# A change to a kernel

A Trainium2 kernel in raw Bass for eight cores. Each change is traced through the code before it is run; then its result is given, and at the end why.

## The inputs

The reference program's inputs, by name, type and shape, before any split over the cores:

~~~text
L0_attn_x: float32 [4, 1024, 128]
L0_attn_wq: float32 [128, 128]
L0_attn_bq: float32 [128]
L0_attn_wk: float32 [128, 128]
L0_attn_bk: float32 [128]
L0_attn_wv: float32 [128, 128]
L0_attn_bv: float32 [128]
L0_attn_wo: float32 [128, 128]
L0_attn_bo: float32 [128]
L0_ffn_W1: float32 [128, 512]
L0_ffn_b1: float32 [512]
L0_ffn_W2: float32 [512, 128]
L0_ffn_b2: float32 [128]
L1_attn_W_Q: float32 [128, 1024]
L1_attn_W_K: float32 [128, 1024]
L1_attn_W_V: float32 [128, 1024]
L1_attn_gn_weight: float32 [128]
L1_attn_gn_bias: float32 [128]
L1_ffn_cn_w1: float32 [128, 128]
L1_ffn_cn_b1: float32 [128]
L1_ffn_cn_w2: float32 [128, 64]
L1_ffn_cn_b2: float32 [64]
L1_ffn_cn_w3: float32 [64, 32]
L1_ffn_cn_b3: float32 [32]
L1_ffn_cn_w4: float32 [32, 1]
L1_ffn_cn_b4: float32 [1]
L1_ffn_gc_w1: float32 [128, 64]
L1_ffn_gc_b1: float32 [64]
L1_ffn_gc_w2: float32 [64, 32]
L1_ffn_gc_b2: float32 [32]
L1_ffn_gc_w3: float32 [32, 1]
L1_ffn_gc_b3: float32 [1]
L1_ffn_adaptive_range: float32 [1]
~~~

## The kernel

This version passes the check below. Parts that the changes do not touch are left out, as marked.

~~~python
from contextlib import ExitStack
import numpy as np
import concourse.bass as bass
from concourse import mybir
F32 = mybir.dt.float32
F32R = mybir.dt.float32r
BF16 = mybir.dt.bfloat16
ALU = mybir.AluOpType
ACT = mybir.ActivationFunctionType
AX = mybir.AxisListType
CORES = 8
BATCHES = 4
BATCH, SEQ, DIM = 1, 1024, 128
TOKENS = BATCH * SEQ
P = 128
N = 512
CPT = N // P
TILES = TOKENS // N
CHUNKS = TOKENS // P
CPB = SEQ // P
OWN = CPB // 2
EPS = 1e-5
START = 1
HEADS, HD = 16, 8
GH = 4
GROUPS = HEADS // GH
SHIFTS = 2
TERMS = 4
ROWS = 2 * TERMS * HD
PAIRS = HEADS // 2
VW = HD + 1
INTER = 512
RHEADS = 8
ROPE_DIM = 64
GAMMA = 0.96875
GN = 16
GW = DIM // GN
BASE_COUPLING = 0.1
CYCLES = 3
class Count:
    def __init__(self, base=0):
        self.base, self.n = base, 0
    def next(self):
        self.n += 1
        return self.base + self.n
def wait_apart(engine, sem, value, passed):
    engine.wait_ge(sem, value)
    engine.sem_inc(passed, 1)
def attend(nc, io, held):
    UQ = N // P
# ... lines 51 to 57 stand in the diff
    OUT_AT, FLIP_AT, SPREAD_AT = 1, 2, 4
    QUERY, KEY = 0, 1
    SIDES = ((KEY, 0), (KEY, 1), (QUERY, 1), (QUERY, 0))
    PLACED = [(i, j) for j in range(GROUPS) for i in range(3)] + [(3, j) for j in range(GROUPS)]
# ... lines 62 to 76 stand in the diff
        identf, attended = held["ident"], held["attended"]
        w, bias = sb("a_w", [P, 5, P]), sb("a_bias", [P, 4])
        early = sb("b_early", [P, 12, N])
        cos, sin = (early[:, 2 * i:2 * i + 2].rearrange("p k n -> p (k n)") for i in range(2))
        xt = sb("a_xt", [P, 2, N])
        ones = sb("a_ones", [1, P])
        cos_part, sin_part = early[:, 4:6], early[:, 6:8]
        turned = early[:, 8:12]
        high, low = sb("a_high", [P, len(SIDES), N], F32R), sb("a_low", [P, len(SIDES), N], F32R)
        place = sb("a_place", [P, 2, 2, GROUPS * P], F32R)
        unit_rows, kept_rows = sb("a_unit_rows", [P, 2]), sb("a_kept_rows", [P, 2])
        q, k_ = sb("b_q", [P, PAIRS, SEQ], F32R), sb("b_k", [P, PAIRS, SEQ], F32R)
        v = sb("b_v", [P, CPB, HEADS, VW])
# ... lines 90 to 96 stand in the diff
        by_token = sb("b_by_token", [P, 2, UQ, GH])
        outs, inverses = sb("b_outs", [P, 2, N]), xt
        x_loaded = [sem(f"a_x_loaded{k}") for k in range(2)]
        angles_loaded = [sem(f"a_angles_loaded{k}") for k in range(2)]
        weights_loaded = [sem(f"a_weights_loaded{z}") for z in range(2)]
        value_weights_loaded, bias_loaded = sem("a_value_weights_loaded"), sem("a_bias_loaded")
        ident_loaded, sums_loaded = sem("a_ident_loaded"), sem("a_sums_loaded")
        cleared, place_ready, rows_ready = sem("a_cleared"), sem("a_place_ready"), sem("a_rows_ready")
        ones_set = sem("a_ones_set")
        projected, angled, turned_ready = sem("a_projected"), sem("a_angled"), sem("a_turned_ready")
        high_ready, low_ready = sem("a_high_ready"), sem("a_low_ready")
        placed, place_read = sem("a_placed"), sem("a_place_read")
        value_done, value_read = sem("a_value_done"), sem("a_value_read")
        consts_loaded = sem("b_consts_loaded")
        w_loaded, w_split = sem("b_w_loaded"), sem("b_w_split")
        shift_loaded = [sem(f"b_shift_loaded{k}") for k in range(2)]
        max_done = sem("b_max_done")
        max_read = sem("b_max_read")
        chain, shift_ready, shift_copied = sem("b_chain"), sem("b_shift_ready"), sem("b_shift_copied")
        misc_done, by_token_ready = sem("b_misc_done"), sem("b_by_token_ready")
        scored, probs_ready, probs_used = sem("b_scored"), sem("b_probs_ready"), sem("b_probs_used")
        out_cleared, out_read = sem("b_out_cleared"), sem("b_out_read")
        attended_ready, inverses_ready = sem("b_attended_ready"), sem("b_inverses_ready")
        block = ctx.enter_context(nc.Block())
        def unit_at(u):
            return u % GROUPS, 1 - u // GROUPS
        def tile_at(m):
# ... lines 124 to 131 stand in the diff
            return 2 * j + h % 2
        def moved(t):
            return 1 + max(at for at, move in enumerate(MOVES) if move[0] == t)
        misc_order = [("turn", 0), ("turn", 1)]
        for u in range(1, UNITS + 1):
            misc_order += [("flip", u - 1), ("spread", u - 1)] + [("turn", u + 1)] * (u + 1 < UNITS)
        def nth(what, u):
            return misc_order.index((what, u)) + 1
        @block.sync
        def _(sp):
            sp.dma_start(w[:, 2:4], io["w0"][:, 2:4]).then_inc(weights_loaded[KEY], 16)
            for k in range(2):
                sp.dma_start(xt[:, k], io["xT"][:, k * N:(k + 1) * N]).then_inc(x_loaded[k], 16)
            sp.dma_start(w[:, 0:2], io["w0"][:, 0:2]).then_inc(weights_loaded[QUERY], 16)
            sp.dma_start(w[:, 4], io["w0"][:, 4]).then_inc(value_weights_loaded, 16)
            sp.dma_start(bv[:], io["bv"][0:1]).then_inc(value_weights_loaded, 16)
            sp.dma_start(held["of_sum"][:], io["of_sum"]).then_inc(sums_loaded, 16)
            def move_shift(u):
                j, half = unit_at(u)
                sp.wait_ge(shift_copied, u + 1)
                for s in range(SHIFTS):
                    for h in range(2):
                        sp.dma_start(q[(1 - h) * ROWS // 2 + s::ROWS, pair_of(j, h), half * N:(half + 1) * N].bitcast(F32),
                                     shift_t[s * GH + h:(s + 1) * GH:2, u % 2]).then_inc(shift_loaded[u % 2], 16)
            move_shift(0)
            sp.dma_start(wqkv[:], io["wqkv"]).then_inc(w_loaded, 16)
            later = [name for name in held if name in io and name not in ("ident", "of_sum")]
            for name in later:
                sp.dma_start(held[name][:], io[name]).then_inc(consts_loaded, 16)
            sp.dma_start(held["residual"][:], io["x"].rearrange("(t c p) d -> p t c d", c=CPT, p=P)).then_inc(consts_loaded, 16)
            for u in range(1, UNITS):
                move_shift(u)
            sp.wait_ge(consts_loaded, (len(later) + 1) * 16)
            for k in range(2):
                sp.wait_ge(shift_loaded[k], UNITS // 2 * SHIFTS * 2 * 16)
        @block.gpsimd
        def _(pool):
            def take_low(i):
                pool.wait_ge(high_ready, i + 1)
                nc.gpsimd.tensor_tensor(low[:, i], turned[:, i], high[:, i].bitcast(F32), ALU.subtract).then_inc(low_ready, 1)
            def divide(u):
                pool.wait_ge(inverses_ready, u + 1)
                nc.gpsimd.tensor_tensor(attended[:, u], outs[:, u % 2], inverses[:, u % 2], ALU.mult).then_inc(attended_ready, 1)
            nc.gpsimd.memset(ones[:], 1.0).then_inc(ones_set, 1)
            nc.gpsimd.memset(place[:].bitcast(F32), 0.0).then_inc(cleared, 1)
            nc.gpsimd.memset(v[:], 1.0).then_inc(ones_set, 1)
            pool.wait_ge(ident_loaded, 16)
            pool.wait_ge(cleared, 1)
            by_head = identf[:].rearrange("p (d g) -> p g d", g=HEADS)
            for z, part, slot in ((KEY, 0, 0), (KEY, 0, 2), (KEY, 1, 1), (KEY, 1, 3), (QUERY, 0, 0), (QUERY, 0, 1), (QUERY, 1, 2), (QUERY, 1, 3)):
                nc.gpsimd.tensor_copy(place[:, z, part].rearrange("p (g r) -> p g r", r=32)[:, :, slot * HD:(slot + 1) * HD],
                                      by_head).then_inc(place_ready, 1)
            for i in range(len(SIDES)):
                take_low(i)
            for u in range(UNITS):
                if u > 0:
                    divide(u - 1)
                if u == 3:
                    pool.wait_ge(w_loaded, 16)
                    nc.gpsimd.tensor_copy(w_high[:], wqkv[:]).then_inc(w_split, 1)
                if u == 4:
                    pool.wait_ge(w_split, 1)
                    nc.gpsimd.tensor_tensor(w_low[:], wqkv[:], w_high[:].bitcast(F32), ALU.subtract).then_inc(w_split, 1)
            divide(UNITS - 1)
        @block.scalar
        def _(act):
            act.dma_start(bias[:], io["bias0"]).then_inc(bias_loaded, 16)
            for k in range(2):
                for t, name in ((cos, "cos0"), (sin, "sin0")):
                    act.dma_start(t[:, k * N:(k + 1) * N], io[name][:, k * N:(k + 1) * N]).then_inc(angles_loaded[k], 16)
                if k == 0:
                    act.dma_start(identf[:], io["ident"]).then_inc(ident_loaded, 16)
            def take_high(i):
                act.wait_ge(turned_ready, i + 1)
                nc.scalar.activation(high[:, i], turned[:, i], ACT.Copy).then_inc(high_ready, 1)
            def read_placed(t, side):
                i, j = PLACED[t]
                z, k = SIDES[i]
                act.wait_ge(placed, t + 1)
                if z == KEY:
                    nc.scalar.activation(k_[:, pair_of(j, side), k * N:(k + 1) * N], score_ps[:, t % BANKS], ACT.Identity,
                                         bias=unit_rows[:, 1 - side:2 - side], scale=kept_rows[:, side:side + 1]).then_inc(place_read, 1)
                else:
                    nc.scalar.activation(q[:, pair_of(j, side), k * N:(k + 1) * N], score_ps[:, t % BANKS], ACT.Copy,
                                         scale=kept_rows[:, side:side + 1]).then_inc(place_read, 1)
            def read_value(k):
                act.wait_ge(value_done, k + 1)
                if k == 0:
                    act.wait_ge(ones_set, 2)
                nc.scalar.activation(v[:, k * CPT:(k + 1) * CPT, :, 0:HD], misc_ps[:].rearrange("p (c h d) -> p c h d", c=CPT, d=HD),
                                     ACT.Copy).then_inc(value_read, 1)
            def read_out(u):
                act.wait_ge(probs_used, (u + 1) * STEPS)
                if u >= 2:
                    act.wait_ge(attended_ready, u - 1)
                nc.scalar.activation(outs[:, u % 2], out_ps[:], ACT.Copy).then_inc(out_read, 1)
            def keep_inverses(u):
                act.wait_ge(misc_done, nth("spread", u))
                if u >= 2:
                    act.wait_ge(attended_ready, u - 1)
                nc.scalar.activation(inverses[:, u % 2], misc_ps[:], ACT.Copy).then_inc(inverses_ready, 1)
            take_high(0)
            take_high(1)
            act.wait_ge(rows_ready, 2)
            read_placed(*MOVES[0])
            take_high(2)
            read_placed(*MOVES[1])
            take_high(3)
            for t, side in MOVES[2:2 * FIRST]:
                read_placed(t, side)
            for what, n in BETWEEN:
                if what == "value":
                    read_value(n)
                else:
                    for side in range(2):
                        read_placed(n, side)
            for u in range(UNITS):
                for kb in range(CPB):
                    for h in range(GH):
                        n = u * STEPS + kb * GH + h
                        act.wait_ge(scored, n + 1)
                        if n >= PROBS:
                            act.wait_ge(probs_used, n - PROBS + 1)
                        nc.scalar.activation(probs[:, n % PROBS], score_ps[:, n % BANKS], ACT.Exp,
                                             scale=float(1.0 / np.sqrt(np.float32(HD)))).then_inc(probs_ready, 1)
                        if u > 0 and (kb, h) == (OUT_AT, 1):
                            read_out(u - 1)
                        if u > 0 and (kb, h) == (SPREAD_AT + 1, 1):
                            keep_inverses(u - 1)
            read_out(UNITS - 1)
            keep_inverses(UNITS - 1)
        @block.vector
        def _(dve):
            nc.vector.memset(out_ps[:], 0.0).then_inc(out_cleared, 1)
# ... lines 266 to 272 stand in the diff
                                               in1=cos[:, at], op0=ALU.add, op1=ALU.mult)
                nc.vector.scalar_tensor_tensor(out=sin_part[:, i % 2], in0=other, scalar=bias[:, 2 * z + 1:2 * z + 2],
                                               in1=sin[:, at], op0=ALU.add, op1=ALU.mult).then_inc(angled, 1)
                dve.wait_ge(angled, i + 1)
                nc.vector.tensor_tensor(turned[:, i], cos_part[:, i % 2], sin_part[:, i % 2], ALU.add).then_inc(turned_ready, 1)
                if i == 0:
                    dve.wait_ge(ident_loaded, 16)
                    by_side = identf[:].rearrange("p (g s r) -> p s g r", g=2, s=2)
                    nc.vector.tensor_reduce(unit_rows[:], by_side[:, :, :, 0:SHIFTS], AX.XY, ALU.add).then_inc(rows_ready, 1)
# ... lines 282 to 294 stand in the diff
                if u >= 2:
                    dve.wait_ge(shift_loaded[u % 2], u // 2 * SHIFTS * 2 * 16)
                nc.vector.tensor_copy(shift_t[:, u % 2], misc_ps[0:SHIFTS * GH]).then_inc(shift_copied, 1)
            def invert(u):
                dve.wait_ge(misc_done, nth("flip", u))
                nc.vector.reciprocal(by_token[:, u % 2].rearrange("p q h -> p (q h)"), misc_ps[:, 0:UQ * GH]).then_inc(by_token_ready, 1)
# ... lines 301 to 311 stand in the diff
                    invert(ahead // STEPS - 1)
                    inverted += 1
            copy_shift(UNITS - 1)
            for u in range(inverted, UNITS):
                invert(u)
        @block.tensor
# ... lines 318 to 324 stand in the diff
                    pe.wait_ge(angled, i - 1)
                nc.tensor.matmul(plain, w[:, 2 * z], xt[:, k], start=True, stop=True)
                nc.tensor.matmul(other, w[:, 2 * z + 1], xt[:, k], start=True, stop=True).then_inc(projected, 1)
            def place_rows(t):
                i, j = PLACED[t]
                z = SIDES[i][0]
                pe.wait_ge(low_ready, i + 1)
                if t >= BANKS:
                    pe.wait_ge(place_read, moved(t - BANKS))
                for part, source in enumerate((high, low)):
                    last = nc.tensor.matmul(score_ps[:, t % BANKS], place[:, z, part, j * P:(j + 1) * P], source[:, i],
                                            start=(part == 0), stop=(part == 1))
                last.then_inc(placed, 1)
            def project_values(k):
                if k:
                    pe.wait_ge(value_read, k)
                else:
                    pe.wait_ge(value_weights_loaded, 2 * 16)
                    pe.wait_ge(ones_set, 1)
                nc.tensor.matmul(misc_ps[:], ones[:], bv[:], start=True, stop=False)
                for c in range(CPT):
                    last = nc.tensor.matmul(misc_ps[:, c * P:(c + 1) * P], xt[:, k, c * P:(c + 1) * P], w[:, 4], start=False, stop=(c == CPT - 1))
                last.then_inc(value_done, 1)
            def max_tile(m):
# ... lines 349 to 365 stand in the diff
                if nth(what, u) > 1:
                    pe.wait_ge({"turn": shift_copied, "flip": by_token_ready, "spread": inverses_ready}[before[0]], before[1] + 1)
                else:
                    pe.wait_ge(value_read, 2)
            def turn(u):
                pe.wait_ge(shift_ready, u + 1)
                misc_free("turn", u)
                for qb in range(UQ):
                    last = nc.tensor.transpose(misc_ps[0:SHIFTS * GH, qb * P:(qb + 1) * P],
                                               shift[:, u % 2, qb].rearrange("p s h -> p (s h)").bitcast(F32), identf[:])
                last.then_inc(misc_done, 1)
            def flip_sums(u):
                pe.wait_ge(out_read, u + 1)
                misc_free("flip", u)
                for qb in range(UQ):
                    last = nc.tensor.matmul(misc_ps[:, qb * GH:(qb + 1) * GH], outs[:, u % 2, qb * P:(qb + 1) * P], held["of_sum"][:],
                                            start=True, stop=True)
                last.then_inc(misc_done, 1)
            def spread_inverses(u):
                pe.wait_ge(by_token_ready, u + 1)
                for qb in range(UQ):
                    for h in range(GH):
                        last = nc.tensor.matmul(misc_ps[32 * h:32 * h + 32, qb * P:(qb + 1) * P],
                                                by_token[:, u % 2, qb, h:h + 1].broadcast_to([P, P // GH]), identf[:], start=True, stop=True)
                last.then_inc(misc_done, 1)
            def beside(m):
                if m % STEPS == TURN_AT and 0 < m // STEPS <= UNITS:
                    turn(m // STEPS - 1)
                if m < SCORES:
                    max_tile(m)
            def apply(u, kb):
                if kb == 0:
                    if u > 0:
                        pe.wait_ge(out_read, u)
                    else:
                        pe.wait_ge(out_cleared, 1)
                pe.wait_ge(probs_ready, u * STEPS + (kb + 1) * GH)
                for at, h in enumerate(SCORE_HEADS):
                    n = u * STEPS + kb * GH + at
                    nc.tensor.matmul(out_ps[32 * h:32 * h + VW], v[:, kb, unit_at(u)[0] * GH + h], probs[:, n % PROBS],
                                     start=(kb == 0), stop=(kb == CPB - 1)).then_inc(probs_used, 1)
            for i in range(len(SIDES)):
                project(i)
            pe.wait_ge(place_ready, 2 * TERMS)
            for t in range(FIRST):
                place_rows(t)
            pe.wait_ge(sums_loaded, 16)
            for m in range(LEAD):
                beside(m)
                if m % 2 and m // 2 < len(BETWEEN):
                    what, n = BETWEEN[m // 2]
                    (place_rows if what == "place" else project_values)(n)
            for u in range(UNITS):
                j, half = unit_at(u)
                pe.wait_ge(shift_loaded[u % 2], (u // 2 + 1) * SHIFTS * 2 * 16)
                for kb in range(CPB):
                    for at, h in enumerate(SCORE_HEADS):
                        n = u * STEPS + kb * GH + at
                        if n >= BANKS:
                            pe.wait_ge(probs_ready, n - BANKS + 1)
                        else:
                            pe.wait_ge(place_read, len(MOVES))
                        nc.tensor.matmul(score_ps[:, n % BANKS], k_[rows_of(h), pair_of(j, h), kb * P:(kb + 1) * P],
                                         q[rows_of(h), pair_of(j, h), half * N:(half + 1) * N], start=True, stop=True).then_inc(scored, 1)
                        beside(n + LEAD)
                    if kb > 0:
                        apply(u, kb - 1)
                    elif u > 0:
                        apply(u - 1, CPB - 1)
                    if kb == FLIP_AT and u > 0:
                        flip_sums(u - 1)
                    if kb == SPREAD_AT and u > 0:
                        spread_inverses(u - 1)
            apply(UNITS - 1, CPB - 1)
            flip_sums(UNITS - 1)
            spread_inverses(UNITS - 1)
def norm_stats(dve, y, stats, mean_var, chain, chained, done, passed):
    for c in range(CPT):
        last = dve.bn_stats(stats[:, c], y[:, c])
    last.then_inc(chain, 1)
    wait_apart(dve, chain, chained.next(), passed)
# ... lines 447 to 449 left out
def norm_apply(dve, y, out, deviation, inverse, mean_var, chain, chained, done):
    dve.reciprocal(inverse, deviation).then_inc(chain, 1)
    dve.wait_ge(chain, chained.next())
    for c in range(CPT):
        last = dve.tensor_scalar(out(c), y[:, c:c + 1], mean_var[:, c, 0:1], inverse[:, c:c + 1],
                                 ALU.subtract, ALU.mult)
    last.then_inc(done, 1)
def project_out_and_ffn(nc, held):
    FB = INTER // P
    with ExitStack() as ctx:
        def sb(name, shape, dt=F32):
            return ctx.enter_context(nc.sbuf_tensor(name, shape, dt))
        def sem(name):
            return ctx.enter_context(nc.semaphore(name))
        wo_ps, y_ps, turn1_ps, turn2_ps = (ctx.enter_context(nc.psum_tensor(f"c_{n}", [P, N], F32))
                                           for n in ("wo_ps", "y_ps", "turn1_ps", "turn2_ps"))
        h_ps = ctx.enter_context(nc.psum_tensor("c_h_ps", [P, FB, N], F32))
# ... lines 467 to 473 left out
        x1t, h = sb("c_x1t", [P, 2, N]), sb("c_h", [P, FB, N])
# ... lines 475 to 484 left out
        chain = [sem(f"c_chain{s}") for s in range(2)]
# ... lines 486 to 493 left out
        block = ctx.enter_context(nc.Block())
        def place(t):
            return TILES - 1 - t
        def tile(t):
            return slice(place(t) * N, (place(t) + 1) * N)
# ... lines 499 to 532 left out
        def _(act):
# ... lines 534 to 547 left out
            def step(t, k, first=False, last=False):
# ... lines 549 to 552 left out
                if not first:
# ... lines 554 to 558 left out
                if not first:
# ... lines 560 to 562 left out
            step(0, 0, first=True)
# ... lines 564 to 567 left out
        def _(pe):
# ... lines 569 to 582 left out
            def step(t, k, first=False, last=False):
# ... lines 584 to 598 left out
                if not first:
# ... lines 600 to 603 left out
            step(0, 0, first=True)
# ... lines 605 to 607 left out
        def _(dve):
            def start(s, t, k, nth):
# ... lines 610 to 617 left out
                norm_stats(nc.vector, y, stats[s], mean_var[s], chain[0], Count(nth), stats_ready[s], passed)
            def finish(s, t, k, nth):
# ... lines 620 to 622 left out
                norm_apply(nc.vector, (y1, y2)[s], lambda c: (x1, x2)[s][:, k, c:c + 1], deviation[s][:], inverse[s][:], mean_var[s],
                           chain[1], Count(nth), normed[s])
            def step(t, k, first=False, last=False):
                if not last:
                    start(0, t + 1, 1 - k, 1 if first else 2 * t)
                if not first:
                    start(1, t - 1, 1 - k, 2 * t if last else 2 * t + 1)
                if not last:
                    finish(0, t + 1, 1 - k, 1 if first else 2 * t)
                if not first:
# ... lines 633 to 635 left out
            step(0, 0, first=True)
# ... lines 637 to 639 left out
def retain(nc, held, r, x3, own, context):
    RW = RHEADS * DIM
    HB = N // DIM
    HALVES = RHEADS // HB
    ITEMS = ("a", "q", "k", "fq", "v", "fk", "g")
    BANKS = len(ITEMS)
    PARTS_OF_NORM = ((CPB // 2, CPB // 2), (CPB // 4, CPB // 4), (0, CPB // 4))
    with ExitStack() as ctx:
        def sb(name, shape, dt=F32):
            return ctx.enter_context(nc.sbuf_tensor(name, shape, dt))
        def sem(name):
            return ctx.enter_context(nc.semaphore(name))
        ps = ctx.enter_context(nc.psum_tensor("d_ps", [P, BANKS, HB, DIM], F32))
        out_ps = ctx.enter_context(nc.psum_tensor("d_out_ps", [P, N], F32))
# ... lines 654 to 690 left out
        chain = [sem(f"e_chain{part}") for part in range(len(PARTS_OF_NORM))]
        passed = sem("e_passed")
        block = ctx.enter_context(nc.Block())
        def bank(kind, half):
            return ps[:, (ITEMS.index(kind) * HALVES + half) % BANKS]
# ... lines 696 to 703 left out
        def _(pool):
# ... lines 705 to 721 left out
            def centre(part):
                first, count = PARTS_OF_NORM[part]
                some, its = slice(first, first + count), slice(first * GN, (first + count) * GN)
# ... lines 725 to 729 left out
                nc.gpsimd.tensor_tensor(y[:, some], centred[:, some], gw[:].unsqueeze(1).broadcast_to([P, count, DIM]),
                                        ALU.mult).then_inc(weighted_ready, 1)
# ... lines 732 to 741 left out
        def _(act):
# ... lines 743 to 757 left out
            def chunks_of(part):
                first, count = PARTS_OF_NORM[part]
                return slice(first, first + count), slice(first * GN, (first + count) * GN)
# ... lines 761 to 801 left out
        def _(dve):
            nc.vector.memset(state[:], 0.0).then_inc(state_ready, 1)
            def rope(n, c, z):
                for half in range(HALVES):
# ... lines 806 to 808 left out
                    nc.vector.tensor_tensor(by_cos[:, z, heads(half)], src, angles[0], ALU.mult)
                    nc.vector.tensor_tensor(by_sin[:, z, heads(half)], src, angles[1], ALU.mult).then_inc(roped[z], 1)
            def decay_q(n, k):
                dve.wait_ge(silu_done[0], n + 1)
                nc.vector.tensor_scalar(qd[:], qkv[:, 0, k], decay[:, 0:1], None, ALU.mult).then_inc(qd_ready, 1)
# ... lines 814 to 817 left out
            def linked(part):
                dve.wait_ge(chain[part], chained[part].next())
            def chunks_of(part):
                first, count = PARTS_OF_NORM[part]
                return range(first, first + count), slice(first, first + count), slice(first * GN, (first + count) * GN)
            def mean(part):
                its_chunks, some, its = chunks_of(part)
                dve.wait_ge(out_read, START + CPB - its_chunks[0])
                nc.vector.tensor_reduce(sums[:, its], groups(r[:, some]), AX.X, ALU.add).then_inc(chain[part], 1)
                linked(part)
                nc.vector.tensor_scalar(means[:, its], sums[:, its], 1.0 / GW, None, ALU.mult).then_inc(means_ready, 1)
            def variance(part):
                _, some, its = chunks_of(part)
                dve.wait_ge(squares_ready, part + 1)
                nc.vector.tensor_reduce(squared[:, its], groups(squares[:, some]), AX.X, ALU.add).then_inc(squared_ready, 1)
            def scale_and_add(part):
# ... lines 834 to 836 left out
                nc.vector.reciprocal(inverse[:, its], deviation[:, its]).then_inc(chain[part], 1)
                linked(part)
                dve.wait_ge(weighted_ready, part + 1)
                nc.vector.tensor_tensor(groups(y[:, some]), groups(y[:, some]),
                                        inverse[:, its].unsqueeze(2).broadcast_to([P, count * GN, GW]), ALU.mult).then_inc(chain[part], 1)
                linked(part)
                nc.vector.tensor_tensor(y[:, some], y[:, some], x2b[:, some], ALU.add).then_inc(chain[part], 1)
# ... lines 844 to 846 left out
                last.then_inc(chain[part], 1)
# ... lines 848 to 851 left out
            def apply(part):
                its_chunks, some, _ = chunks_of(part)
                dve.wait_ge(spread_ready, part + 1)
                nc.vector.reciprocal(shrink[:, some], spread[:, some]).then_inc(chain[part], 1)
                linked(part)
                for c in its_chunks:
                    last = nc.vector.tensor_scalar(x3[:, c], y[:, c], mean_var[:, c, 0:1], shrink[:, c:c + 1], ALU.subtract, ALU.mult)
                last.then_inc(x3_ready, 1)
            def pick_own(part):
# ... lines 861 to 864 left out
                nc.vector.tensor_scalar(own[:, mine], evens, pick[:, 0:1], None, ALU.mult).then_inc(chain[part], 1)
                linked(part)
                nc.vector.scalar_tensor_tensor(out=own[:, mine], in0=odds, scalar=pick[:, 1:2], in1=own[:, mine], op0=ALU.mult, op1=ALU.add)
            between = {4: ((mean, 0),), 5: ((variance, 0),), 6: ((mean, 1), (scale_and_add, 0)), 7: ((variance, 1), (apply, 0), (scale_and_add, 1))}
            for c in range(CPB):
                k, ahead = c % 2, c < CPB - 1
                for half in range(HALVES):
                    dve.wait_ge(made["a"], c * HALVES + half + 1)
                    nc.vector.tensor_tensor(am[:, heads(half)], bank("a", half), mask[:].unsqueeze(1).broadcast_to([P, HB, P]),
                                            ALU.mult).then_inc(a_masked, 1)
# ... lines 875 to 879 left out
                for half in range(HALVES if ahead else 0):
# ... lines 881 to 883 left out
                    nc.vector.scalar_tensor_tensor(out=flat, in0=flat, scalar=keep[:, c:c + 1],
                                                   in1=bank("g", half).rearrange("p h v -> p (h v)"),
                                                   op0=ALU.mult, op1=ALU.add).then_inc(state_ready, 1)
# ... lines 887 to 893 left out
        def _(pe):
            def project(n, k, kind):
                for half in range(HALVES):
# ... lines 897 to 899 left out
                    for m, (x, w) in enumerate(terms):
                        last = nc.tensor.matmul(bank(kind, half).rearrange("p h v -> p (h v)"), x[:, k],
                                                w[:, "qkv".index(kind), half * N:(half + 1) * N],
# ... lines 903 to 956 left out
            for part, (first, count) in enumerate(PARTS_OF_NORM):
                pe.wait_ge(x3_ready, part + 1)
                for c in range(first, first + count):
                    prod = nc.tensor.matmul(mean_ps, x3[:, c], token_mean[:], start=(part == 0 and c == first), stop=(first == 0 and c == count - 1))
            prod.then_inc(mean_done, 1)
def couple(nc, held, own, context, out):
    PAIR = OWN // 2
    W = PAIR * P
    LAYERS = 4
    with ExitStack() as ctx:
        def sb(name, shape, dt=F32):
            return ctx.enter_context(nc.sbuf_tensor(name, shape, dt))
        def sem(name):
            return ctx.enter_context(nc.semaphore(name))
        def psum(name, shape):
            return ctx.enter_context(nc.psum_tensor(name, shape, F32))
        uv_ps = psum("f_uv_ps", [P, 2, N])
        l1_ps = [psum(f"f_l1_ps{m}", [P, N]) for m in range(2)]
        l23_ps = [psum(f"f_l23_ps{m}", [P, N]) for m in range(2)]
        l4_ps = psum("f_l4_ps", [P, N])
# ... lines 977 to 1004 left out
        block = ctx.enter_context(nc.Block())
        pair_of = [slice(m * PAIR, (m + 1) * PAIR) for m in range(2)]
        @block.sync
        def _(sp):
            for m in range(2):
                sp.wait_ge(normed_ready, m + 1)
                sp.dma_start(out[m * PAIR:(m + 1) * PAIR].rearrange("c p d -> p c d"), normed[:, pair_of[m]]).then_inc(stored, 16)
            sp.wait_ge(stored, 2 * 16)
        @block.gpsimd
        def _(pool):
            nc.gpsimd.memset(eps[:], EPS).then_inc(eps_set, 1)
            for quarter, (source, turn) in enumerate(((2, 1.0), (3, -1.0), (0, -1.0), (1, 1.0))):
                nc.gpsimd.tensor_scalar(twisted[:, :, quarter * DIM // 4:(quarter + 1) * DIM // 4],
                                        own[:, :, source * DIM // 4:(source + 1) * DIM // 4], turn, None, ALU.mult).then_inc(twisted_ready, 1)
        @block.scalar
        def _(act):
# ... lines 1021 to 1054 left out
            for m in range(2):
                act.wait_ge(stats_ready[m], 1)
                nc.scalar.activation(deviation[:, pair_of[m]], mean_var[:, pair_of[m], 1], ACT.Sqrt, bias=eps[:, 0:1]).then_inc(deviation_ready[m], 1)
        @block.tensor
        def _(pe):
# ... lines 1060 to 1064 left out
            for m in range(2):
                pe.wait_ge(turn_read, m + 1)
                nc.tensor.matmul(l1_ps[m][:, 0:W], w1[:], xt[:, pair_of[m]].rearrange("p c t -> p (c t)"), start=True, stop=True).then_inc(layer_done[m], 1)
# ... lines 1068 to 1101 left out
        def _(dve):
            for m in range(2):
                dve.wait_ge(turned, m + 1)
                nc.vector.tensor_copy(xt[:, pair_of[m]].rearrange("p c t -> p (c t)"), l23_ps[m][:, 0:W]).then_inc(turn_read, 1)
            nc.vector.tensor_scalar(w1_turned[:], w1t[:], sign[:, 0:1], None, ALU.mult)
            nc.vector.tensor_scalar(half_b[:], cb[:, 0:2], 0.5, None, ALU.mult)
            nc.vector.tensor_scalar(ranges[:, 0:1], cb[:, 2:3], 0.3, None, ALU.mult)
            nc.vector.tensor_scalar(ranges[:, 1:2], cb[:, 2:3], 0.7, None, ALU.mult).then_inc(small_ready, 1)
# ... lines 1110 to 1114 left out
            nc.vector.tensor_scalar(base[:], tanh_g[:], ranges[:, 1:2], BASE_COUPLING, ALU.mult, ALU.add).then_inc(base_ready, 1)
            dve.wait_ge(base_ready, 1)
            def turn_on(cycle, m):
                dve.wait_ge(layer_read[m], LAYERS * (cycle + 1))
                if cycle == 0:
                    nc.vector.memset(along[:, 0, m], 1.0)
                    nc.vector.tensor_scalar(across[:, 0, m], tanh_t[:, m], ranges[:, 0:1], base[:, 0:1], ALU.mult, ALU.add).then_inc(turn_chain[m], 1)
                else:
                    nc.vector.tensor_scalar(coupling[:, m], tanh_t[:, m], ranges[:, 0:1], base[:, 0:1], ALU.mult, ALU.add).then_inc(turn_chain[m], 1)
                    dve.wait_ge(turn_chain[m], 3 * cycle - 1)
                    old_along, old_across = along[:, cycle - 1, m], across[:, cycle - 1, m]
                    nc.vector.tensor_tensor(along[:, cycle, m], old_across, coupling[:, m], ALU.mult)
                    nc.vector.tensor_tensor(across[:, cycle, m], old_along, coupling[:, m], ALU.mult).then_inc(turn_chain[m], 1)
# ... lines 1128 to 1131 left out
                if cycle < CYCLES - 1:
# ... lines 1133 to 1135 left out
                    for c in range(PAIR):
                        nc.vector.tensor_scalar(mixed[:, m, c], uv[:, 0, m * PAIR + c], along[:, cycle, m, c:c + 1], None, ALU.mult).then_inc(mix_chain[m], 1)
                    dve.wait_ge(mix_chain[m], (cycle + 1) * PAIR)
                    for c in range(PAIR):
                        last = nc.vector.scalar_tensor_tensor(out=mixed[:, m, c], in0=uv[:, 1, m * PAIR + c], scalar=across[:, cycle, m, c:c + 1],
                                                              in1=mixed[:, m, c], op0=ALU.mult, op1=ALU.add)
                    last.then_inc(mixed_ready[m], 1)
            def finish(m):
                dve.wait_ge(twisted_ready, 4)
                chained = Count()
                chain = final_chain[m]
                for c in range(m * PAIR, (m + 1) * PAIR):
                    nc.vector.tensor_scalar(y[:, c], twisted[:, c], across[:, CYCLES - 1, m, c % PAIR:c % PAIR + 1], None, ALU.mult)
                last = nc.vector.tensor_scalar(step_a[:, m], along[:, CYCLES - 1, m], 1.0, None, ALU.add)
                last.then_inc(chain, 1)
                dve.wait_ge(chain, chained.next())
                for c in range(m * PAIR, (m + 1) * PAIR):
                    last = nc.vector.scalar_tensor_tensor(out=y[:, c], in0=own[:, c], scalar=step_a[:, m, c % PAIR:c % PAIR + 1], in1=y[:, c],
                                                          op0=ALU.mult, op1=ALU.add)
                last.then_inc(chain, 1)
                dve.wait_ge(chain, chained.next())
                for c in range(m * PAIR, (m + 1) * PAIR):
                    last = nc.vector.bn_stats(stats[:, c], y[:, c])
                last.then_inc(chain, 1)
                dve.wait_ge(chain, chained.next())
# ... lines 1161 to 1163 left out
            def apply(m):
                dve.wait_ge(deviation_ready[m], 1)
                nc.vector.reciprocal(inverse[:, pair_of[m]], deviation[:, pair_of[m]]).then_inc(final_chain[m], 1)
                dve.wait_ge(final_chain[m], 4)
                for c in range(m * PAIR, (m + 1) * PAIR):
                    last = nc.vector.tensor_scalar(normed[:, c], y[:, c], mean_var[:, c, 0:1], inverse[:, c:c + 1], ALU.subtract, ALU.mult)
# ... lines 1170 to 1177 left out
def build(nc, io, out):
    with ExitStack() as ctx:
        def sb(name, shape, dt=F32):
            return ctx.enter_context(nc.sbuf_tensor(name, shape, dt))
# ... lines 1182 to 1185 left out
        held["residual"], held["attended"] = sb("held_residual", [P, 2, CPT, P]), sb("held_attended", [P, GROUPS * 2, N])
        held["stored"] = ctx.enter_context(nc.semaphore("out_stored"))
# ... lines 1188 to 1195 left out
def _layout(x, batch, half):
# ... lines 1197 to 1202 left out
    other = _np.arange(DIM).reshape(HEADS, 2, HD // 2)[:, ::-1].reshape(-1)
    wq, wk, wv = a["L0_attn_wq"], a["L0_attn_wk"], a["L0_attn_wv"]
    by_dim = _np.arange(DIM).reshape(HEADS, HD).T.reshape(-1)
    other = other[by_dim]
    arrays["w0"] = _np.stack([wq[by_dim].T, wq[other].T, wk[by_dim].T, wk[other].T, wv.T], 1)
    bq, bk = a["L0_attn_bq"], a["L0_attn_bk"]
    arrays["bias0"] = _np.stack([bq[by_dim], bq[other], bk[by_dim], bk[other]], 1)
# ... lines 1210 to 1216 left out
    by_head = a["L0_attn_wo"].T.reshape(GROUPS, GH, HD, DIM).transpose(1, 2, 0, 3)
    arrays["woT"] = _np.concatenate([by_head, _np.zeros((GH, P // GH - HD, GROUPS, DIM), f)], 1).reshape(P, GROUPS, DIM)
    arrays["of_sum"] = _np.eye(P, dtype=f)[:, HD::P // GH]
# ... lines 1220 to 1271 left out
~~~

## The check

Each version is built for the chip and then run in the instruction-level simulator with its race detector on. The run must end, and the outputs must be finite and agree with the reference within bounds. A version can fail by a data race, a semaphore race, a deadlock, NaN or inf, wrong values, a read of memory that it has not written, or a refusal by the build. The simulator fills memory that was never written with NaN and refuses most reads of bytes that still belong to an earlier tile. The race detector takes semaphore waits and drains, with what follows from them, as order. Queue order serves between TensorE's matmuls and transposes, except in the row-tile case below; on another engine it does not order a compute instruction's write after an earlier compute instruction's read, whatever the distance. It also counts as data races, when nothing orders them, two engines on one PSUM bank and 32-partition quadrant, reads included; two matmuls from different row tiles of one tiling mode into one bank and quadrant; and two Pool instructions in which different Q7 cores both read or both write the same 16 partitions, the cores being counted from each operand's start partition. A wait on an engine's compute instruction covers its earlier compute instructions. Most reads of SBUF or PSUM bytes last written under another tensor's name are refused, padding included.

## Change 1, to the kernel above

~~~diff
--- before.py
+++ after.py
@@ -51,7 +51,7 @@
     UNITS = GROUPS * SEQ // N
     STEPS = GH * CPB
     SCORES = UNITS * STEPS
-    BANKS = 3
+    BANKS, MAX_BANKS = 2, 4
     LEAD = STEPS + 12
     TURN_AT = 6
     PROBS = 12
@@ -62,15 +62,14 @@
     FIRST = 3
     BETWEEN = [("place", 3), ("place", 4), ("place", 5), ("value", 0), ("place", 6), ("place", 7), ("place", 8), ("value", 1)]
     BETWEEN += [("place", t) for t in range(9, len(PLACED))]
-    MOVES = [(t, side) for side in range(2) for t in range(FIRST)]
-    MOVES += [(t, side) for t in range(FIRST, len(PLACED)) for side in range(2)]
-    SCORE_HEADS, MAX_HEADS = (0, 2, 1, 3), (2, 0, 3, 1)
+    MOVES = [(t, side) for t in range(len(PLACED)) for side in range(2)]
+    SCORE_HEADS, MAX_HEADS = (0, 1, 2, 3), (2, 0, 3, 1)
     with ExitStack() as ctx:
         def sb(name, shape, dt=F32):
             return ctx.enter_context(nc.sbuf_tensor(name, shape, dt))
         def sem(name):
             return ctx.enter_context(nc.semaphore(name))
-        max_ps = ctx.enter_context(nc.psum_tensor("b_max_ps", [P, BANKS, N], F32))
+        max_ps = ctx.enter_context(nc.psum_tensor("b_max_ps", [P, MAX_BANKS, N], F32))
         score_ps = ctx.enter_context(nc.psum_tensor("b_score_ps", [P, BANKS, N], F32))
         out_ps = ctx.enter_context(nc.psum_tensor("b_out_ps", [P, N], F32))
         misc_ps = ctx.enter_context(nc.psum_tensor("b_misc_ps", [P, N], F32))
@@ -90,7 +89,7 @@
         wqkv = sb("b_wqkv", io["wqkv"].shape)
         w_high, w_low = held["w_high"], held["w_low"]
         probs = early[:]
-        half_max, full_max = sb("b_half_max", [P, 2, GH, UQ, 2]), sb("b_full_max", [P, GH, UQ])
+        full_max = sb("b_full_max", [P, 2, GH, UQ])
         shift = sb("b_shift", [P, 2, UQ, SHIFTS, GH], F32R)
         shift_t = sb("b_shift_t", [SHIFTS * GH, 2, N])
         bv = shift_t[0:1, 1]
@@ -124,8 +123,8 @@
             u, i = divmod(m, STEPS)
             if u == 0:
                 half, i = divmod(i, STEPS // 2)
-                return u, MAX_HEADS[2 * half + i % 2], i // 4, i // 2 % 2
-            return u, MAX_HEADS[i % GH], i // GH // 2, i // GH % 2
+                return u, MAX_HEADS[2 * half + i // 2 % 2], i // 4, i % 2
+            return u, MAX_HEADS[i // 2 % GH], i // 2 // GH, i % 2
         def rows_of(h):
             return slice(h // 2 * ROWS, h // 2 * ROWS + ROWS)
         def pair_of(j, h):
@@ -266,7 +265,7 @@
             dve.wait_ge(bias_loaded, 16)
             for i, (z, k) in enumerate(SIDES):
                 at = slice(k * N, (k + 1) * N)
-                plain, other = (max_ps[:, 0], max_ps[:, 1]) if i % 2 == 0 else (max_ps[:, 2], misc_ps[:])
+                plain, other = (max_ps[:, i % 2 * 2], max_ps[:, i % 2 * 2 + 1])
                 dve.wait_ge(angles_loaded[k], 2 * 16)
                 dve.wait_ge(projected, i + 1)
                 nc.vector.scalar_tensor_tensor(out=cos_part[:, i % 2], in0=plain, scalar=bias[:, 2 * z:2 * z + 1],
@@ -282,13 +281,10 @@
                     nc.vector.tensor_reduce(kept_rows[:], by_side, AX.XY, ALU.add).then_inc(rows_ready, 1)
             def split(u):
                 part = [shift[:, u % 2, :, s].rearrange("p q h -> p h q") for s in range(SHIFTS)]
-                halves = half_max[:, u % 2]
-                dve.wait_ge(max_read, (u + 1) * STEPS)
-                nc.vector.tensor_tensor(full_max[:], halves[:, :, :, 0], halves[:, :, :, 1], ALU.max).then_inc(chain, 1)
-                dve.wait_ge(chain, 2 * u + 1)
-                nc.vector.tensor_scalar(part[0], full_max[:], -1.0, None, ALU.mult).then_inc(chain, 1)
-                dve.wait_ge(chain, 2 * u + 2)
-                nc.vector.scalar_tensor_tensor(out=part[1], in0=full_max[:], scalar=-1.0, in1=part[0].bitcast(F32),
+                dve.wait_ge(max_read, (u + 1) * STEPS // 2)
+                nc.vector.tensor_scalar(part[0], full_max[:, u % 2], -1.0, None, ALU.mult).then_inc(chain, 1)
+                dve.wait_ge(chain, u + 1)
+                nc.vector.scalar_tensor_tensor(out=part[1], in0=full_max[:, u % 2], scalar=-1.0, in1=part[0].bitcast(F32),
                                                op0=ALU.mult, op1=ALU.subtract).then_inc(shift_ready, 1)
             def copy_shift(u):
                 dve.wait_ge(misc_done, nth("turn", u))
@@ -301,11 +297,13 @@
             inverted = 0
             for m in range(SCORES):
                 u, hh, qb, keys = tile_at(m)
-                dve.wait_ge(max_done, m + 1)
-                nc.vector.tensor_reduce(half_max[:, u % 2, hh, qb, keys:keys + 1], max_ps[:, m % BANKS], AX.X, ALU.max).then_inc(max_read, 1)
+                if keys == 1:
+                    first = (m - 1) % MAX_BANKS
+                    dve.wait_ge(max_done, m + 1)
+                    nc.vector.tensor_reduce(full_max[:, u % 2, hh, qb:qb + 1], max_ps[:, first:first + 2], AX.XY, ALU.max).then_inc(max_read, 1)
                 if m % STEPS == STEPS - 1:
                     split(u)
-                if u > 0 and m % STEPS == TURN_AT - BANKS:
+                if u > 0 and m % STEPS == TURN_AT - MAX_BANKS + 1:
                     copy_shift(u - 1)
                 ahead = m + 1 - LEAD - (FLIP_AT + 1) * GH
                 if ahead >= STEPS and ahead % STEPS == 0:
@@ -318,7 +316,7 @@
         def _(pe):
             def project(i):
                 z, k = SIDES[i]
-                plain, other = (max_ps[:, 0], max_ps[:, 1]) if i % 2 == 0 else (max_ps[:, 2], misc_ps[:])
+                plain, other = (max_ps[:, i % 2 * 2], max_ps[:, i % 2 * 2 + 1])
                 pe.wait_ge(weights_loaded[z], 16)
                 pe.wait_ge(x_loaded[k], 16)
                 if i >= 2:
@@ -349,17 +347,17 @@
                 u, hh, qb, keys = tile_at(m)
                 j, half = unit_at(u)
                 if m == 0:
-                    pe.wait_ge(place_read, FIRST)
+                    pe.wait_ge(place_read, 2 * FIRST - 1)
                 elif m == STEPS // 2:
                     pe.wait_ge(place_read, 2 * FIRST)
                 elif m % STEPS == 0 and u <= GROUPS:
                     pe.wait_ge(place_read, moved(FIRST * (u + 1) - 1) if u < GROUPS else len(MOVES))
-                if m >= BANKS:
-                    pe.wait_ge(max_read, m - BANKS + 1)
+                if m >= MAX_BANKS:
+                    pe.wait_ge(max_read, (m - MAX_BANKS) // 2 + 1)
                 else:
                     pe.wait_ge(angled, len(SIDES))
                 first = half * N + qb * P
-                nc.tensor.matmul(max_ps[:, m % BANKS], q[rows_of(hh), pair_of(j, hh), first:first + P],
+                nc.tensor.matmul(max_ps[:, m % MAX_BANKS], q[rows_of(hh), pair_of(j, hh), first:first + P],
                                  k_[rows_of(hh), pair_of(j, hh), keys * N:(keys + 1) * N], start=True, stop=True).then_inc(max_done, 1)
             def misc_free(what, u):
                 before = misc_order[nth(what, u) - 2]
~~~

### Trace

1. The diff in its order.
 - Constants: `score_ps` goes from 3 banks to 2, and `max_ps` gets `MAX_BANKS = 4`.
 - `MOVES` becomes tile-major. `SCORE_HEADS` becomes (0, 1, 2, 3).
 - `half_max` goes away. `full_max` is [P, 2, GH, UQ].
 - `tile_at` makes the two key halves of one (head, qb) adjacent in m.
 - DVE projection reads and PE `project` use `max_ps` banks 0,1 or 2,3. `misc_ps` leaves the projection.
 - `split` loses its max step, and its `chain` and `max_read` counts change.
 - The DVE loop reduces two banks at odd m. The `copy_shift` trigger is rewritten.
 - `max_tile` gets new `place_read` and `max_read` waits and bank numbers.

2. Space. PSUM in `attend` is 4 + 2 + 1 + 1 = 8 banks of 2 KiB, against 3 + 3 + 1 + 1 before, so the Trainium skill's eight banks (PSUM page) are exactly filled. In SBUF, `half_max` and the old `full_max` (64 and 16 floats) give way to 32 floats, so usage shrinks.

3. `project`. i=0 writes banks 0,1; i=1 writes 2,3; i=2 waits `angled` 1 and writes 0,1; i=3 waits `angled` 2 and writes 2,3. The second `scalar_tensor_tensor` increments `angled` and follows the first, so each wait covers both reads. Before reading, DVE waits `projected` i+1, which the second matmul raises. Max tiles 0 to 3 wait `angled` 4, so every projection read is over before a max tile lands.

4. Placement on two banks. With tile-major `MOVES`, moved(t) = 2t+2. Does `place_rows(2)`, which now waits `place_read` 2, hang? ACT runs high 0, high 1, move (0,0), high 2, move (0,1), high 3, then (1,0), (1,1), (2,0), (2,1). Move (0,0) needs `placed` 1, and `place_rows(0)` needs only low 0, which is available. High 2 feeds low 2, move (0,1) brings `place_read` to 2, and `place_rows(2)` then writes bank 0. No cycle forms. t=3 waits moved(1) = 4, t=4 waits 6, and t=15 waits moved(13) = 28. ACT follows `BETWEEN` in the same order as PE, with both sides per tile, so the counts match.

5. First max tiles. m=0 waits `place_read` 5: moves (0,0), (0,1), (1,0), (1,1), (2,0). Heads 2 and 0 use side 0, that is, key halves t=0,1 and query half 1 from t=2, unit 0's half. All three are in. m=16 turns to heads 3 and 1 and waits 6, which adds (2,1). m=32 waits moved(5) = 12; the `BETWEEN` entries end at m=29, so those tiles have been issued.

6. Coverage by `tile_at`. In unit 0 each half has i = 0..15: keys i%2, head i//2%2, qb i//4. That is 2×2×4 distinct tiles. In later units, i = 0..31 gives keys i%2, head index i//2%4, qb i//8. Pairs (m-1, m) with m odd share head and qb, so one reduction yields that pair's full maximum.

7. The new reduction. m=1 gives first=0, m=3 gives 2, m=5 gives 0; the slice never wraps. The input [P, 2, 512] reduced over XY leaves one value per partition for a [P, 1] output, the same form of output as the old X reduction. VectorE may read PSUM, and a single instruction may span banks by the Trainium skill's advanced details. The wait on `max_done` m+1 covers tile m-1 too, since matmuls finish in program order.

8. Bank reuse. m=4 and m=5 wait `max_read` 1, the reduction of banks 0,1. m=6 and m=7 wait 2. m=255 waits 251//2+1 = 126, which covers pair 125 (tiles 250, 251), the last user of banks 2,3. PE writes the other two banks while DVE reads, and two row tiles never meet in one bank without that wait.

9. `split`. At m = 32u+31 the increments total 16(u+1), equal to `(u + 1) * STEPS // 2`. `chain` now rises once per unit and the wait is u+1. Both same-engine reads are therefore fenced.

10. Does unit u+2 overwrite `full_max[:, u % 2]` unordered after `split(u)` reads it? DVE queue order does not count. However, `turn(u)` waits `shift_ready` u+1 on PE before tile 32(u+1)+6, and unit u+2's reductions wait `max_done` of tiles issued later. That path orders the write after both reads. `shift` reuse closes similarly: `copy_shift(u)` waits for the transposes before `split(u+2)`.

11. `copy_shift` trigger: 6 - 4 + 1 = 3, so after pair (2,3) DVE waits for `turn`, issued before tile 6 of the unit. PE must get past tiles 4 and 5, which need only that unit's pair (0,1), already reduced. For u=1: m=36, 37 wait `max_read` 17, reached at m=33. No deadlock there. `invert(0)` falls at m=87 and waits for `flip_sums(0)`, issued after n=43 and tile 87; tile 87 needs only pair (82,83). `turn(2)` at m=102 needs `inverses_ready` 1, and `copy_shift(2)` at m=99 comes after `invert(0)`, so the order agrees with `misc_order`. At the end DVE does `copy_shift(7)` and then inverts 6 and 7, again in that order.

12. Scores on two banks. Heads 0 and 2 now share bank 0 and lie in different row tiles. Can n=2 meet n=0? n=2 waits `probs_ready` 1, raised after ACT's read, which waited for score 0. In general n waits for activation n-2, so write, read and write are chained. n=0 and 1 wait `place_read` 32. ACT at n-2 needs `probs_used` n-13, already supplied by earlier `apply` calls. At n=40 PE waits for activation 38, behind `read_out(0)`, whose `probs_used` 32 was issued before n=36. `apply` uses the same `SCORE_HEADS`, so each probability slot meets its head, and outputs land in separate quadrants.

13. `misc_ps` is now first written by `project_values(0)`; its later waits (`value_read`, `misc_free`) stand as before. No printed line still names `half_max`.

14. Forecast: no fault was found. The riskiest new access is the two-bank reduction into `full_max` with its reuse two units later. The `max_read` wait in `max_tile` closes the bank side, and `shift_ready` through `turn` and `max_done` closes the buffer side. A pass is expected.

Verdict before the run: it passes the check (chance of passing: 88 in 100).

### Result

The version passed the check. It also gave the right result on a Trainium2 chip.

## Why change 1 passed

A near version deadlocked:

~~~text
DeadlockException: Deadlock detected!
simulate(): machine quiescent with 41 timeline(s) still parked — deadlock:
  core 0 I-1095: parked on SemWait { wait: SyncWait { sync_type: semaphore, id: 129, ant_name: Some("b_max_done"), wait_mode: sem_ge_imm, wait_value: Some(2), wait_reg: None }, receive_overhead_ns: 7 }
  core 0 I-1449: parked on SemWait { wait: SyncWait { sync_type: semaphore, id: 121, ant_name: Some("a_place_read"), wait_mode: sem_ge_imm, wait_value: Some(4), wait_reg: None }, receive_overhead_ns: 29 }
[cut]
~~~

From that version to this one:

~~~diff
--- before.py
+++ after.py
@@ -63,6 +63,5 @@
     BETWEEN = [("place", 3), ("place", 4), ("place", 5), ("value", 0), ("place", 6), ("place", 7), ("place", 8), ("value", 1)]
     BETWEEN += [("place", t) for t in range(9, len(PLACED))]
-    MOVES = [(t, side) for side in range(2) for t in range(FIRST)]
-    MOVES += [(t, side) for t in range(FIRST, len(PLACED)) for side in range(2)]
+    MOVES = [(t, side) for t in range(len(PLACED)) for side in range(2)]
     SCORE_HEADS, MAX_HEADS = (0, 1, 2, 3), (2, 0, 3, 1)
     with ExitStack() as ctx:
@@ -349,5 +348,5 @@
                 j, half = unit_at(u)
                 if m == 0:
-                    pe.wait_ge(place_read, FIRST)
+                    pe.wait_ge(place_read, 2 * FIRST - 1)
                 elif m == STEPS // 2:
                     pe.wait_ge(place_read, 2 * FIRST)
~~~

The tightest place is placement on two score banks. With `BANKS` at 2, `place_rows(2)` is the first to reuse a bank, so it waits `place_read` for `moved(0)`.

In this version `MOVES` is tile-major, so `moved(0)` is 2. Moves (0,0) and (0,1) need only `placed` 1, which `place_rows(0)` gives, so the wait is met.

The near version kept all side-0 moves of tiles 0 to 2 first. There move (0,1) stands at index 3, so `moved(0)` is 4. Move (2,0) stands ahead of it and waits `placed` 3, which only `place_rows(2)` can raise. The message shows `a_place_read` parked on 4: only PE waits on that semaphore, and only `place_rows(2)` waits for 4 there. It also shows `b_max_done` parked on 2, which is DVE at its first reduction (m=1), starved of max tiles.

The old order suited three banks: tile 2 had its own bank.

The reorder also requires `2 * FIRST - 1`: unit 0's first heads need (0,0), (1,0) and (2,0), and the third is now the fifth move. A wait of 3 would cover only (0,0), (0,1) and (1,0) (not run).

The deciding rule is in the code: ACT makes its moves in `MOVES` order and the bank wait counts them.

The trace in hindsight. The forecast was right. Step 4 decided it: it ran the new move order against `moved(0)` = 2 and found no cycle, and the near version's wait of 4 shows the cycle it had to exclude. Step 5 closed the companion wait of 5. The result settles that the build accepts the two-bank `AX.XY` reduction of step 7 and the eight full PSUM banks of step 2, and that the simulator and a chip run give right values with them. No step rested on a left-out line.

To carry over. When a bank ring shrinks, recompute each reuse wait against the order in which the reader frees banks: no read queued ahead of the awaited one may need the write that is waiting. When that order changes, recount every wait on the same counter.
